# A change to a kernel

A Trainium2 kernel in raw Bass. Each change is traced through the code before it is run; then its result is given, and at the end why.

## The inputs

From the reference program:

~~~python
kernel_name = 'mk_adaln_attn_ffn_d1_seqx_r8_9083c5'
~~~

The reference program's inputs, by name, type and shape:

~~~text
x: float32 [64, 32, 128]
cond_1024: float32 [64, 128]
mask_Bx1x1xS_ff0: float32 [64, 1, 1, 32]
L0_cond_c_attn_w: float32 [128, 384]
L0_cond_c_attn_b: float32 [384]
L0_cond_c_proj_w: float32 [128, 128]
L0_cond_c_proj_b: float32 [128]
L0_cond_uk_w: float32 [128, 128]
L0_cond_uk_b: float32 [128]
L0_cond_uv_w: float32 [128, 128]
L0_cond_uv_b: float32 [128]
L0_attn_q_proj_w: float32 [128, 128]
L0_attn_k_proj_w: float32 [128, 128]
L0_attn_v_proj_w: float32 [128, 128]
L0_attn_b_proj_w: float32 [4, 128]
L0_attn_q_conv_w: float32 [128, 4]
L0_attn_k_conv_w: float32 [128, 4]
L0_attn_v_conv_w: float32 [128, 4]
L0_attn_fir_short_w: float32 [4, 32, 7]
L0_attn_fir_long_w: float32 [4, 32, 31]
L0_attn_alpha: float32 [4, 1]
L0_attn_gmix_w1: float32 [256, 128]
L0_attn_gmix_b1: float32 [256]
L0_attn_gmix_w2: float32 [16, 256]
L0_attn_gmix_b2: float32 [16]
L0_attn_o_norm_w: float32 [32]
L0_attn_o_proj_w: float32 [128, 128]
L0_cond2_WQ_w: float32 [128, 1024]
L0_cond2_WQ_b: float32 [1024]
L0_cond2_WK_w: float32 [128, 1024]
L0_cond2_WK_b: float32 [1024]
L0_cond2_WV_w: float32 [128, 1024]
L0_cond2_WV_b: float32 [1024]
L0_cond2_WO_w: float32 [1024, 128]
L0_cond2_WO_b: float32 [128]
L0_ffn_router_w: float32 [8, 128]
L0_ffn_router_b: float32 [8]
L0_ffn_fc1_w: float32 [8, 512, 128]
L0_ffn_fc1_b: float32 [8, 512]
L0_ffn_fc2_w: float32 [8, 128, 512]
L0_ffn_fc2_b: float32 [8, 128]
L0_ffn_layer_scale: float32 [8, 128]
~~~

## The kernel

This version passes the check below. Parts that the changes do not touch are left out, as marked.

~~~python
import numpy as np
import concourse.bass as bass
from concourse import mybir
from contextlib import ExitStack
NB, L, D = 64, 32, 128
N = NB * L
P = 128
T = N // P
J = P // L
CH = 4
NC = N // CH
H1, D1 = 16, 8
G1 = 4
K1 = L + 1
H2, D2 = 4, 32
# ... lines 16 to 23 left out
TH, NH = T // 2, N // 2
# ... lines 25 to 32 left out
CONSTS = [("ident", P), ("hm2", H2), ("ones", P), ("before", P), ("hm4", G1), ("hmv", P), ("hm16", H1),
          ("jm4", J), ("c01", K1), ("nonc", K1), ("maskn", 64), ("maska", 64), ("band", K3), ("jm2", 2),
          ("rank", E), ("ebase", E), ("dummy", 2 * T), ("seg8", E * 8), ("seg4", E * 4), ("seg16", E * T), ("tok", T), ("empty", SP), ("slotix", 3)]
WEIGHTS = [("wqkv", 3 * D), ("cproj", D), ("ukT", D), ("uvT", D), ("condT", NB),
           ("bq1", 1), ("bk1", 1), ("ukb", 1), ("uvb", 1), ("cpb", 1), ("bv1r", D),
           ("qpT", D), ("kpT", D), ("vpT", D),
           ("bpT", H2), ("gw1T", 2 * D), ("gw2T", 2 * H1), ("opT", D), ("wq3", C3 * P), ("wk3", C3 * P),
           ("wv3", C3 * P), ("wo3", C3 * P), ("rwT", E),
           ("cwq", 4), ("cwk", 4), ("cwv", 4),
# ... lines 42 to 50 left out
def program(nc, xT, w, cst, mask, fc1, fc2, xscr, yscr, nscr, vscr, uscr, zscr, out):
# ... lines 52 to 56 left out
    with ctx:
# ... lines 58 to 73 left out
        def wt(name, a=0, b=None):
            o, n = wo[name]
            return W[:, o + a:o + (n if b is None else b)]
        def cs(name, a=0, b=None):
            o, n = co[name]
            return Cn[:, o + a:o + (n if b is None else b)]
# ... lines 80 to 86 left out
        ident = cs("ident")
        def br(at, n):
            return AR[:, AREA_A + at:AREA_A + at + n]
        def bank(i, cols=512, at=0):
            return PS[:, i, at:at + cols]
# ... lines 92 to 95 left out
        P1 = ar(7264, 1056).rearrange("p (r h k) -> p r h k", r=2, h=H1)
        Pn1 = ar(8320, 512)
        PT1 = ar(8832, 1024).rearrange("p (r g n) -> p r g n", r=2, g=G1)
        Vt1 = ar(9856, 512).rearrange("p (j c) -> p j c", j=J)
        Vx1 = ar(10368, 1024).rearrange("p (r j c) -> p r j c", r=2, j=J)
        Z1 = AR[0:64, 11392:13440].rearrange("p (t c) -> p t c", t=T)
        Mk = ar(13440, 528).rearrange("p (t k) -> p t k", t=T)
        aT1 = ar(13968, 256).rearrange("p (r n) -> p r n", r=2)
        Pie1 = ar(14224, 128).rearrange("p (r j h) -> p r j h", r=2, j=J)
        PiT1 = ar(14352, 256).rearrange("p (r n) -> p r n", r=2)
        Xr = ar(14608, 512).rearrange("p (j o n) -> p j o n", j=J, o=4)
        mx1 = small(2 * H1).rearrange("p (r h) -> p r h", r=2)
        sm1 = small(H1)
        rs1 = small(H1)
        vie = br(0, 1024).rearrange("p (b h) -> p b h", h=H1)
        Z2s = AR[0:64, AREA_A + 1024:AREA_A + 3072].rearrange("p (h c) -> p h c", h=H3)
# ... lines 112 to 118 stand in the diff
        OS = br(4384, NH).rearrange("p (t h c) -> p t h c", t=TH, h=H2)
        OT = br(5408, NH)
        VB = br(6432, NH).rearrange("p (h t c) -> p h t c", h=H2, t=TH)
        PN = br(6432, NH).rearrange("p (i k) -> p i k", i=L)
        U = br(7456, NH).rearrange("p (i c) -> p i c", i=L)
        prod = [br(8480 + NH * i, NH).rearrange("p (b l) -> p b l", b=NB // 2) for i in range(2)]
        DV = br(8480, 3 * NH).rearrange("p (t r c) -> p t r c", t=TH, r=3)
        DD = br(2240, NH).rearrange("p (t h c) -> p t h c", t=TH, h=H2)
        fs = br(10528, NH).rearrange("p (b l) -> p b l", b=NB // 2)
        GN = br(11552, 2048).rearrange("p (h t n) -> p h t n", h=H2, t=TH)
        tmpU = br(11552, 31 * L).rearrange("p (i c) -> p i c", i=31)
        tmpP = br(8480, 31 * (D2 - DS)).rearrange("p (i c) -> p i c", i=31)
        UT = br(12576, NH).rearrange("p (h t c) -> p h t c", h=H2, t=TH)
        GA = br(13600, 2048).rearrange("p (h t n) -> p h t n", h=H2, t=TH)
        BR = br(15648, 4096).rearrange("p (t r h c) -> p t r h c", t=TH, r=4, h=H2)
        beta, nk, nq, cf1, cf2 = (small(TH * H2).rearrange("p (h t) -> p h t", h=H2) for _ in range(5))
# ... lines 135 to 151 left out
        FW = br(0, 8192).rearrange("p (e s n) -> p e s n", e=E, s=2)
# ... lines 153 to 169 left out
        X1 = br(8192, N).rearrange("p (t c) -> p t c", t=T)
        YG = br(10240, 2 * N).rearrange("p (s t c) -> p s t c", s=2, t=T)
        RO = br(14336, N).rearrange("p (t c) -> p t c", t=T)
# ... lines 173 to 187 left out
        (b_pad, b_cv, b_silu, b_qm, b_qa, b_sq, b_coef, b_vb, b_gsc, b_vd, b_u0, b_nd, b_pn, b_solved, b_ud,
# ... lines 189 to 202 left out
        for half in range(2):
            USES += [(half, n, c) for n in "vkq" for c in range(2)] + [(half, n, 0) for n in ("vt0", "vt1", "beta", "nk", "nq")]
            USES += [(half, "gn", h) for h in range(H2)] + [(half, "ga", h) for h in range(H2)]
            USES += [(half, "g1", n) for n in range(4)] + [(half, "g2", 0)] + [(half, n, c) for n in ("fs", "fl") for c in range(2)]
            USES += [(half, "o", n) for n in range(4)] + [(half, "ot", c) for c in range(2)] + [(half, "op", c) for c in range(2)]
        def use(half, name, n=0):
            i = USES.index((half, name, n))
            return 6 + i % 2, b_full[i % 2], b_free[i % 2], i // 2 + 1
        def await_full(eng, *u):
            b, full, _, n = use(*u)
            eng.wait_ge(full, n)
            return b
        def await_freed(eng, *u):
            _, _, free, n = use(*u)
            eng.wait_ge(free, n)
        def freed(ins, *u):
            ins.then_inc(use(*u)[2], 1)
        @block.sync
        def _(sp):
# ... lines 222 to 233 left out
            def pairs(half):
                sp.wait_ge(b_vb, half + 1)
                sp.dma_start(vscr[half], br(6432, NH)).then_inc(b_vd, 16)
# ... lines 237 to 239 left out
                sp.wait_ge(b_gsc, H2 * (half + 1))
# ... lines 241 to 250 left out
                sp.dma_start(br(12576, NH), uscr[half]).then_inc(b_utm, 16)
# ... lines 252 to 259 left out
            for c in range(2):
                await_freed(sp, 1, "op", c)
# ... lines 262 to 279 left out
        def _(pool):
# ... lines 281 to 289 left out
            pool.tensor_tensor(vie, vimg[:, :].rearrange("p (b o) -> p b o", o=1).broadcast_to([P, NB, H1]),
                               cs("hm16").rearrange("p (o h) -> p o h", o=1).broadcast_to([P, NB, H1]), ALU.mult).then_inc(s_vie, 1)
            pool.wait_ge(s_am, 16 * J)
            pool.tensor_tensor(Mk[:, :, :], Mk[:, :, :], cs("nonc").rearrange("p (o k) -> p o k", o=1).broadcast_to([P, T, K1]), ALU.add).then_inc(s_mk, 1)
            hm4 = cs("hm4").rearrange("p (o h u) -> p o h u", o=1, u=1).broadcast_to([P, G1, 4, K1])
            def expand(t):
                if t % 4 == 0:
                    pool.wait_ge(s_k00, 16 * (t // 4 + 1))
                    pool.wait_ge(s_ksw, 16 * (t // 4 + 1))
                if t >= 2:
                    pool.wait_ge(a_s, t - 1)
                pool.tensor_tensor(Kx[:, t % 2], K0[:, :, t % TH, :].rearrange("p g (o k) -> p g o k", o=1).broadcast_to([P, G1, 4, K1]),
                                   hm4, ALU.mult).then_inc(a_kx, 1)
            def repeat(t):
                pool.wait_ge(s_x[t // 4], 16)
                if t >= 1:
                    pool.wait_ge(a_v, t)
                pool.tensor_copy(Xr, XT[:, t * P:(t + 1) * P].rearrange("p (j o n) -> p j o n", j=J, o=1).broadcast_to([P, J, 4, L])).then_inc(a_xr, 1)
            def shift(t):
                pool.wait_ge(a_mx, t + 1)
                pool.tensor_tensor(S2[:, t % 2], S2[:, t % 2], mx1[:, t % 2].rearrange("p (h o) -> p h o", o=1).broadcast_to([P, H1, K1]),
                                   ALU.subtract).then_inc(a_s3, 1)
            def values(t):
                pool.wait_ge(a_vt, t + 1)
                if t >= 2:
                    pool.wait_ge(a_pv, t - 1)
# ... lines 316 to 327 stand in the diff
                for i in range(1, 4):
                    pool.wait_ge(b_qm, 4 * half + i + 1)
                    if i > 1:
                        pool.wait_ge(b_qa, 3 * half + i - 1)
                    pool.tensor_tensor(qkv3[0], qkv3[0], prod[i % 2], ALU.add).then_inc(b_qa, 1)
            def v_scaled(half):
                pool.wait_ge(b_coef, half + 1)
                for c in range(2):
                    await_freed(pool, half, f"vt{c}")
                if half:
                    pool.wait_ge(b_solved, 2)
                pool.tensor_tensor(VB, BR[:, :, 2].rearrange("p t h c -> p h t c"),
                                   cf1.rearrange("p h (t o) -> p h t o", o=1).broadcast_to([P, H2, TH, D2]), ALU.mult).then_inc(b_vb, 1)
            def couplings(half):
                for h in range(H2):
                    await_freed(pool, half, "gn", h)
                    pool.tensor_tensor(GN[:, h], GN[:, h], cf2[:, h].rearrange("p (t o) -> p t o", o=1).broadcast_to([P, TH, 64]), ALU.mult).then_inc(b_gsc, 1)
            def short_sum(half, a, b):
                for lag in range(a, b):
                    pool.wait_ge(b_fm, 7 * half + lag + 1)
                    if lag > 1:
                        pool.wait_ge(b_fa, 6 * half + lag - 1)
                    pool.tensor_tensor(fs[:, :, lag:L], fs[:, :, lag:L], prod[lag % 2][:, :, 0:L - lag], ALU.add).then_inc(b_fa, 1)
# ... lines 351 to 368 left out
            def deviations(half):
                pool.wait_ge(b_st, half + 1)
                pool.wait_ge(b_solved, 2 * half + 2)
                for t in range(TH):
                    pool.tensor_tensor(DV[:, t].rearrange("p r (h c) -> p (r h) c", h=H2), BR[:, t, 0:3].rearrange("p r h c -> p (r h) c"),
                                       mu[:, t, 0:3].rearrange("p r (h o) -> p (r h) o", o=1).broadcast_to([P, 12, D2]), ALU.subtract).then_inc(b_dev, 1)
            def mix(half):
                pool.wait_ge(b_wts, half + 1)
                for g in range(2):
                    v = BR[:, 4 * g:4 * g + 4, 0:1]
                    pool.tensor_tensor(v.rearrange("p t r h c -> p t (r h) c"), v.rearrange("p t r h c -> p t (r h) c"),
                                       gate[:, 4 * g:4 * g + 4, 0:1].rearrange("p t r (h o) -> p t (r h) o", o=1).broadcast_to([P, 4, H2, D2]), ALU.mult).then_inc(b_mixp, 1)
            def zero3():
# ... lines 382 to 385 left out
                pool.tensor_copy(EZ[:, :, D], cs("empty")).then_inc(d_zt, 1)
                pool.tensor_copy(Y[:, :, D], cs("tok")).then_inc(c_zero, 1)
            def shift3(t):
                pool.wait_ge(c_mx, t + 1)
                pool.tensor_tensor(Sc, Sc, mx3.rearrange("p (h o) -> p h o", o=1).broadcast_to([P, H3, K3]), ALU.subtract).then_inc(c_s3, 1)
            def diag3(t):
                pool.wait_ge(c_ptc, t + 1)
                if t >= 1:
                    pool.wait_ge(c_pv, t)
                pool.tensor_tensor(PTd, PTc.rearrange("p (h o q) -> p h o q", h=H3, o=1).broadcast_to([P, H3, 2, L]),
                                   cs("jm2").rearrange("p (o i u) -> p o i u", o=1, u=1).broadcast_to([P, H3, 2, L]), ALU.mult).then_inc(c_ptd, 1)
            def tile3(t, pieces=()):
                if t >= 1:
                    diag3(t - 1)
                if t < T:
                    shift3(t)
                for piece in pieces:
                    piece(1)
            def scatter(s, a, b):
# ... lines 405 to 410 stand in the diff
                      (lambda h: short_sum(h, 5, 7), lambda h: solve(h, 0, 4)), (lambda h: solve(h, 4, 12),), (lambda h: solve(h, 12, L - 1),), (deviations,))
            for piece in PIECES[0]:
                piece(0)
            for i in range(1, TH - 1):
                tile1(TH + 1 + i, PIECES[i])
            tile1(T)
            for piece in PIECES[-1]:
                piece(0)
            mix(0)
            zero3()
            for t in range(TH):
                tile3(t, PIECES[t])
            mix(1)
            for t in range(TH, T + 1):
                tile3(t)
                for k, (a, b) in enumerate(ROUTES[:2]):
                    at = a + 2 * (t - b - 4) if k == 0 else a + 2 * (t - T)
                    if a <= at < b:
# ... lines 429 to 448 left out
        def _(pe):
            mm = pe.matmul
            def q_proj(n):
                pe.wait_ge(s_x[n], 16)
                mm(bank(n if n < 2 else 6), wt("wqkv", 0, D), XT[:, n * NC:(n + 1) * NC], start=True, stop=True).then_inc(s_qp, 1)
            def k_proj(n):
                mm(bank(2 + n if n < 2 else 7), wt("wqkv", D, 2 * D), XT[:, n * NC:(n + 1) * NC], start=True, stop=True).then_inc(s_kp, 1)
            pe.wait_ge(s_w, 16)
            mm(bank(4, NB), wt("ukT"), wt("condT"), start=True, stop=True)
            mm(bank(4, NB, NB), wt("uvT"), wt("condT"), start=True, stop=True).then_inc(s_img, 1)
# ... lines 459 to 462 left out
            for t in range(T):
                if t % 4 == 0 and t >= 8:
                    pe.wait_ge(s_z1, t // 4 - 1)
                ins = mm(PS[0:64, 6 + (t // 4) % 2, (t % 4) * P:(t % 4 + 1) * P], vie[:, J * t:J * t + J, :], wt("cproj"), start=True, stop=True)
                if t % 4 == 3:
                    ins.then_inc(s_z1p, 1)
            def image_values():
                pe.wait_ge(s_wb, 16)
                pe.wait_ge(s_z1, 4)
                for i, name in enumerate(("wk3", "wv3")):
                    for c in range(C3):
                        ins = mm(bank(6 + i, NB, NB * c), wt(name, c * P, (c + 1) * P), wt("condT"), start=True, stop=True)
                ins.then_inc(s_ak, 1)
            def image_output(r):
# ... lines 477 to 479 left out
                for i in range(8):
                    h = 8 * r + i
                    o = 64 * (h % 2)
                    ins = mm(PS[0:64, 6 + (h % 2), (i // 2) * P:(i // 2 + 1) * P], av3[o:o + 64, (h // 2) * NB:(h // 2 + 1) * NB],
                             wt("wo3", (h // 2) * P, (h // 2 + 1) * P)[o:o + 64], start=True, stop=True)
                ins.then_inc(s_z2p, 1)
            def scores(t):
# ... lines 487 to 492 left out
                for g in range(G1):
                    ins = mm(PS[:, g // 2, (g % 2) * 132:(g % 2 + 1) * 132], Qd[:, g, (t % TH) * P:(t % TH + 1) * P],
                             Kx[:, t % 2, g].rearrange("p h k -> p (h k)"), start=True, stop=True)
                ins.then_inc(a_s, 1)
            def v_rows(t):
# ... lines 498 to 502 left out
                for j in range(J):
                    ins = mm(PS[:, 3, j * P:(j + 1) * P], Xr[:, j].rearrange("p o n -> p (o n)"),
# ... lines 505 to 515 left out
            def weigh(t):
# ... lines 517 to 520 left out
                for j in range(J):
                    for g in range(G1):
                        ins = mm(PS[32 * g:32 * g + 32, 5, 32 * j:32 * j + 32], Vx1[:, t % 2, j, 32 * g:32 * g + 32],
                                 PT1[:, t % 2, g, 32 * j:32 * j + 32], start=True, stop=True)
                ins.then_inc(a_pv, 1)
            def project(t):
                pe.wait_ge(a_at, t + 1)
                mm(PS[:, 4, P:2 * P], Z1[:, t, :], PiT1[0:64, t % 2], start=True, stop=False)
                mm(PS[:, 4, P:2 * P], wt("cproj"), aT1[:, t % 2], start=False, stop=True).then_inc(a_h, 1)
# ... lines 530 to 549 left out
            def take(half, name, n=0):
                b, _, free, count = use(half, name, n)
                if count > 1:
                    pe.wait_ge(free, count - 1)
                return b
            def filled(ins, half, name, n=0):
                ins.then_inc(use(half, name, n)[1], 1)
            def proj(half):
# ... lines 558 to 560 left out
                for i, name in ((2, "v"), (1, "k"), (0, "q")):
                    for c in range(2):
                        n = 2 * half + c
                        pe.wait_ge(a_hs, 4 * n + 4)
                        b = take(half, name, c)
                        filled(mm(bank(b), wt(name + "pT"), hT[:, n * NC:(n + 1) * NC], start=True, stop=True), half, name, c)
            def v_turn(half):
                pe.wait_ge(b_silu, 3 * half + 1)
                for c in range(2):
                    b = take(half, f"vt{c}")
                    for i in range(4):
                        t = 4 * c + i
                        ins = pe.transpose(bank(b, P, i * P), qkv[2][:, t * P:(t + 1) * P], ident)
                    filled(ins, half, f"vt{c}")
                b = take(half, "beta")
                for t in range(TH):
# ... lines 577 to 589 stand in the diff
                    for t in range(TH):
                        for f in range(2):
                            c0 = t * P + 64 * f
                            ins = mm(PS[64 * f:64 * f + 64, b, 64 * t:64 * t + 64], lhs[32 * h:32 * h + 32, c0:c0 + 64],
# ... lines 594 to 600 stand in the diff
            def gates(half):
                for n in range(4):
                    m, c = n // 2, n % 2
                    b = take(half, "g1", n)
                    filled(mm(bank(b), wt("gw1T", m * P, (m + 1) * P), hT[:, (2 * half + c) * NC:(2 * half + c + 1) * NC], start=True, stop=True), half, "g1", n)
                for n in (2, 3):
                    await_freed(pe, half, "g1", n)
                b = take(half, "g2")
                for t in range(TH):
                    for m in range(2):
                        ins = mm(bank(b, H1, H1 * t), g1T[:, m, t * P:(t + 1) * P], wt("gw2T", m * H1, (m + 1) * H1), start=(m == 0), stop=(m == 1))
                filled(ins, half, "g2")
            def filters_turn(half):
                for name, x, done, n in (("fs", fs, b_fa, 6 * half + 6), ("fl", fl, b_fl, half + 1)):
                    pe.wait_ge(done, n)
                    for c in range(2):
                        b = take(half, name, c)
# ... lines 618 to 620 left out
                        filled(ins, half, name, c)
            def read_out(half):
                pe.wait_ge(b_utm, 16 * (half + 1))
                for n in range(4):
                    c, f = n // 2, n % 2
                    b = take(half, "o", n)
                    for i in range(4):
                        for h in range(H2):
                            ins = mm(PS[64 * f:64 * f + 64, b, i * P + 32 * h:i * P + 32 * h + 32], GA[64 * f:64 * f + 64, h, 4 * c + i, :],
                                     UT[64 * f:64 * f + 64, h, 4 * c + i, :], start=True, stop=True)
                    filled(ins, half, "o", n)
            def out_proj(half):
                for c in range(2):
                    pe.wait_ge(b_on, 2 * half + c + 1)
                    b = take(half, "ot", c)
                    for i in range(4):
                        ins = pe.transpose(bank(b, P, i * P), O[:, 4 * c + i].rearrange("p h c -> p (h c)"), ident)
                    filled(ins, half, "ot", c)
                for c in range(2):
                    await_freed(pe, half, "ot", c)
                    b = take(half, "op", c)
                    filled(mm(bank(b), wt("opT"), OT[:, c * NC:(c + 1) * NC], start=True, stop=True), half, "op", c)
            def proj3(t, name, done):
                x = XT[:, t * P:(t + 1) * P]
                for c in range(C3):
                    if name == "wk3" and c % 4 == 0:
                        pe.wait_ge(c_qs, 2 * t + 1 + c // 4)
                    ins = mm(PS[:, c // 4, (c % 4) * P:(c % 4 + 1) * P], wt(name, c * P, (c + 1) * P), x, start=True, stop=True)
# ... lines 649 to 655 left out
            def weigh3(t):
# ... lines 657 to 662 left out
                for f in range(2):
                    for h in range(H3):
                        o = 64 * (h % 2)
                        ins = mm(PS[o:o + 64, 4 + f, (h // 2) * 64:(h // 2 + 1) * 64], kt3[64 * f:64 * f + 64, 64 * h:64 * h + 64],
# ... lines 667 to 673 left out
            def scores3(t):
# ... lines 675 to 677 left out
                for j in range(J):
                    for c in range(C3):
                        ins = mm(PS[32 * j:32 * j + 32, 2 + c // 4, (c % 4) * 68:(c % 4 + 1) * 68], qs[:, c, 32 * j:32 * j + 32],
                                 kx3[:, c, j].rearrange("p h k -> p (h k)"), start=True, stop=True)
                ins.then_inc(c_s, 1)
            def output3(t):
                pe.wait_ge(c_at, 2 * t + 2)
                mm(bank(4, P), Z2[:, t * P:(t + 1) * P], PiT3, start=True, stop=False)
                for c in range(C3):
                    ins = mm(bank(4, P), wt("wo3", c * P, (c + 1) * P), aT3[:, c, :], start=False, stop=(c == C3 - 1))
                ins.then_inc(c_y, 1)
            def turn3(t):
                pe.wait_ge(c_ys, t + 1)
                pe.transpose(bank(5, P), YT, ident)
                mm(bank(5, E, P), YT, wt("rwT"), start=True, stop=True).then_inc(c_yt, 1)
            def tile3(t, pieces=()):
                if t < T:
                    if t % (T // CH) == 0:
                        await_freed(pe, t // TH, "op", t // 4 % 2)
                    if t >= 1:
                        pe.wait_ge(c_ts, 2 * t)
                    proj3(t, "wq3", c_q)
                    proj3(t, "wk3", c_k)
                if t >= 1:
                    image3(t - 1)
                    weigh3(t - 1)
                if t < T:
                    keys3(t)
                    scores3(t)
                for piece in pieces:
                    piece(1)
                if t >= 1:
                    output3(t - 1)
                    turn3(t - 1)
            image_values()
            for t in range(TH):
# ... lines 714 to 720 stand in the diff
                piece(0)
            for i in range(1, TH - 1):
                tile1(TH + 1 + i, PIECES[i])
            for t in range(T, T + 2):
                tile1(t)
            read_out(0)
            out_proj(0)
            pe.wait_ge(s_z2, 16)
            for t in range(TH):
                tile3(t, PIECES[t] if t < TH - 1 else ())
            read_out(1)
            out_proj(1)
            def count(k, s, a, b):
                pe.wait_ge(d_oh, k + 1)
                ohf = OH[:, s, a:b].rearrange("p t e -> p (t e)")
                bk, c0 = (1 if s else 6), a * E
                mm(bank(bk, (b - a) * E, c0), cs("before"), ohf, start=True, stop=True)
                mm(bank(bk, (b - a) * E, c0 + T * E), cs("ones"), ohf, start=True, stop=True).then_inc(d_cum, 1)
# ... lines 739 to 754 left out
            def rows_in(e):
# ... lines 756 to 758 left out
                for s, (a, b) in enumerate(RPARTS):
                    ins = pe.transpose(bank(0, b - a, a), XG[0:b - a, e % 2, s, 0:D], cs("ident")[0:b - a, 0:b - a])
                ins.then_inc(d_xt, 1)
            def hidden(e):
                pe.wait_ge(d_xts, e + 1)
                for m in range(HC):
                    if e:
                        pe.wait_ge(d_f1s, HC * (e - 1) + m + 1)
                    mm(bank(1 + m, CAP), FW[:, e, 0, m * P:(m + 1) * P], XGT[:, e % 2], start=True, stop=True).then_inc(d_f1, 1)
            def result(e):
                if e:
                    pe.wait_ge(d_ye, e)
                for m in range(HC):
                    pe.wait_ge(d_f1s, HC * e + m + 1)
                    ins = mm(bank(5, CAP), FW[:, e, 1, m * P:(m + 1) * P], GH[:, e % 2, m], start=(m == 0), stop=(m == HC - 1))
# ... lines 774 to 791 left out
        def _(act):
# ... lines 793 to 812 left out
            def turned(t):
# ... lines 814 to 816 left out
                A(PT1[:, t % 2].rearrange("p g n -> p (g n)"), bank(2), ACT.Copy).then_inc(a_pt, 1)
                if t >= 2:
                    act.wait_ge(a_h, t - 1)
                A(PiT1[0:64, t % 2], PS[0:64, 4, 0:P], ACT.Copy).then_inc(a_pt, 1)
            def weighed(t):
                act.wait_ge(a_pv, t + 1)
                A(aT1[:, t % 2], bank(5, P), ACT.Copy).then_inc(a_at, 1)
# ... lines 824 to 827 left out
                if 1 <= t <= T:
                    softexp(t - 1)
                for piece in pieces:
                    piece(0)
                if t >= 2:
                    weighed(t - 2)
                    projected(t - 2)
                if 1 <= t <= T:
                    turned(t - 1)
                if t in (5, 8):
                    k_swizzle(2 if t == 5 else 3)
            def out_of_bank(dst, src, *u, func=ACT.Copy, **kw):
                freed(A(dst, src, func, **kw), *u)
            def inputs(half):
                act.wait_ge(b_pad, half + 1)
                for i, name in ((2, "v"), (1, "k"), (0, "q")):
# ... lines 844 to 849 stand in the diff
                for c in range(2):
                    b = await_full(act, half, f"vt{c}")
                    freed(A(BR[:, 4 * c:4 * c + 4, 2].rearrange("p t h c -> p t (h c)"), bank(b).rearrange("p (t n) -> p t n", n=P), ACT.Copy), half, f"vt{c}")
                act.wait_ge(b_cv, 2 * half + 2)
# ... lines 854 to 874 stand in the diff
                        act.wait_ge(b_fa, 6 * half + lag - 2)
                    if lag:
                        A(prod[lag % 2][:, :, 0:L - lag], qkv3[2][:, :, 0:L - lag], ACT.Copy, scale=wt("firs", 6 - lag, 7 - lag)).then_inc(b_fm, 1)
                    else:
                        A(fs, qkv3[2], ACT.Copy, scale=wt("firs", 6, 7)).then_inc(b_fm, 1)
            def gelus(half):
                for n in range(4):
                    m, c = n // 2, n % 2
                    b = await_full(act, half, "g1", n)
                    freed(A(g1T[:, m, c * NC:(c + 1) * NC], bank(b), ACT.Gelu, bias=wt("gb1", m, m + 1)), half, "g1", n)
                b = await_full(act, half, "g2")
                freed(A(gate.rearrange("p t r h -> p (t r h)"), bank(b, TH * H1), ACT.Copy), half, "g2")
            def rows_out(half):
                for r, name in ((0, "fs"), (1, "fl")):
                    for c in range(2):
                        b = await_full(act, half, name, c)
                        freed(A(BR[:, 4 * c:4 * c + 4, r].rearrange("p t h c -> p t (h c)"), bank(b).rearrange("p (t n) -> p t n", n=P), ACT.Copy), half, name, c)
            def variances(half):
                for t in range(TH):
                    act.wait_ge(b_dev, TH * half + t + 1)
                    A(DV[:, t], DV[:, t], ACT.Square).then_inc(b_dsq, 1)
            def delta_variance(half):
                for g in range(2):
                    act.wait_ge(b_dd, 2 * half + g + 1)
                    A(DD[:, 4 * g:4 * g + 4], DD[:, 4 * g:4 * g + 4], ACT.Square).then_inc(b_ddsq, 1)
                act.wait_ge(b_std, half + 1)
                A(sd, sd, ACT.Sqrt, scale=1.0 / (D2 - 1)).then_inc(b_stds, 1)
# ... lines 902 to 904 left out
            def finish(half):
                for g in range(2):
                    act.wait_ge(b_mix, 2 * half + g + 1)
                    A(OS[:, 4 * g:4 * g + 4], O[:, 4 * g:4 * g + 4], ACT.Square).then_inc(b_osq, 1)
                act.wait_ge(b_ors, 2 * half + 1)
                A(oms, oms, ACT.Sqrt).then_inc(b_ors, 1)
                for c in range(2):
                    b = await_full(act, half, "ot", c)
                    freed(A(OT[:, c * NC:(c + 1) * NC], bank(b), ACT.Copy, scale=wt("onw")), half, "ot", c)
# ... lines 914 to 925 left out
            def image3s(t):
                act.wait_ge(c_pit, t + 1)
                A(PiT3, PS[0:64, 4, 0:P], ACT.Copy).then_inc(c_pits, 1)
            def keys3s(t):
                act.wait_ge(c_t, t + 1)
                for i in range(2):
                    A(kt3[:, 512 * i:512 * i + 512], bank(i), ACT.Copy).then_inc(c_ts, 1)
            def weighed3(t):
                act.wait_ge(c_pv, t + 1)
                for f in range(2):
                    A(aT3[:, :, 64 * f:64 * f + 64], bank(4 + f).rearrange("p (c n) -> p c n", c=C3), ACT.Copy).then_inc(c_at, 1)
            def out3(t):
# ... lines 938 to 940 left out
                A(Y[:, t, 0:D], bank(5, P), ACT.Copy).then_inc(c_ytm, 1)
# ... lines 942 to 966 left out
            for i in range(4):
                act.wait_ge(s_z1p, i + 1)
                A(Z1[:, 4 * i:4 * i + 4, :].rearrange("p t c -> p (t c)"), PS[0:64, 6 + i % 2, :], ACT.Copy).then_inc(s_z1, 1)
            act.wait_ge(s_wb, 16)
            act.wait_ge(s_ak, 1)
            for c in range(C3):
                A(ak3[:, c * NB:(c + 1) * NB], bank(6, NB, NB * c), ACT.Identity, bias=wt("bk3", c, c + 1))
            for c in range(C3):
                ins = A(av3[:, c * NB:(c + 1) * NB], bank(7, NB, NB * c), ACT.Identity, bias=wt("bv3", c, c + 1))
            ins.then_inc(s_ak3, 2)
            for t in range(TH):
                tile1(t)
                if t in (1, 3):
                    r = t // 2
                    act.wait_ge(s_z2p, r + 1)
# ... lines 982 to 988 stand in the diff
            for piece in PIECES[0]:
                piece(0)
            for i in range(1, TH - 1):
                tile1(TH + 1 + i, PIECES[i])
            for t in range(T, T + 2):
                tile1(t)
            for rest in (variances, delta_variance, gate_exp, finish):
                rest(0)
            for t in range(TH):
                tile3(t, PIECES[t] if t < TH - 1 else ())
            for rest in (variances, delta_variance, gate_exp, finish):
                rest(1)
            for t in range(TH, T + 1):
                tile3(t)
                for k, (a, b) in enumerate(ROUTES):
# ... lines 1004 to 1011 left out
        def _(dve):
            chain = [0]
            def link(ins):
                chain[0] += 1
                ins.then_inc(ch_v, 1)
                dve.wait_ge(ch_v, chain[0])
# ... lines 1018 to 1034 left out
            def mask1(t):
                dve.wait_ge(a_s, t + 1)
                for i in range(2):
                    dve.scalar_tensor_tensor(out=S2[:, t % 2, 8 * i:8 * i + 8, :], in0=PS[:, i, 0:264].rearrange("p (h k) -> p h k", h=8),
                                             scalar=float(1.0 / np.sqrt(np.float32(D1))),
                                             in1=cs("c01").rearrange("p (o k) -> p o k", o=1).broadcast_to([P, 8, K1]),
# ... lines 1041 to 1050 left out
            def norm1(t):
                dve.wait_ge(a_p, t + 1)
                link(dve.tensor_reduce(sm1, P1[:, t % 2], AX.X, ALU.add))
                link(dve.reciprocal(rs1, sm1))
# ... lines 1055 to 1059 left out
                dve.tensor_tensor(Pie1[:, t % 2], sm1.rearrange("p (o h) -> p o h", o=1).broadcast_to([P, J, H1]),
                                  cs("jm4").rearrange("p (j o) -> p j o", o=1).broadcast_to([P, J, H1]), ALU.mult).then_inc(a_pie, 1)
# ... lines 1062 to 1069 left out
                    q_swizzle(2 if t == 5 else 3)
                for piece in pieces:
                    piece(0)
                if 1 <= t <= T:
                    norm1(t - 1)
            def convolve(half, i, name):
                for c in range(2):
                    await_freed(dve, half, name, c)
                y = qkv3[i]
                link(dve.tensor_scalar(y, pre[i][:, :, 0:L], wt("cw" + name, 0, 1), None, ALU.mult))
                for k in range(1, 4):
                    ins = dve.scalar_tensor_tensor(out=y, in0=pre[i][:, :, k:k + L], scalar=wt("cw" + name, k, k + 1), in1=y, op0=ALU.mult, op1=ALU.add)
                    if k < 3:
                        link(ins)
                ins.then_inc(b_cv, 1)
# ... lines 1085 to 1093 stand in the diff
            def couple(half, name, lag=None):
                G, m = (GN, "maskn") if name == "gn" else (GA, "maska")
                for h in range(H2):
                    b = await_full(dve, half, name, h)
                    freed(dve.tensor_tensor(G[:, h], bank(b).rearrange("p (t n) -> p t n", n=64),
                                            cs(m).rearrange("p (o n) -> p o n", o=1).broadcast_to([P, TH, 64]), ALU.mult), half, name, h)
                    if lag:
                        long_filter(half, lag + 2 * h, lag + 2 * h + 2)
            def long_filter(half, a, b):
                v = qkv3[2]
                if a == 0:
                    dve.wait_ge(b_silu, 3 * half + 1)
                    link(dve.tensor_scalar(fl, v, wt("firl", 30, 31), None, ALU.mult))
                for lag in range(max(a, 1), b):
                    ins = dve.scalar_tensor_tensor(out=fl[:, :, lag:L], in0=v[:, :, 0:L - lag], scalar=wt("firl", 30 - lag, 31 - lag),
                                                   in1=fl[:, :, lag:L], op0=ALU.mult, op1=ALU.add)
# ... lines 1110 to 1113 left out
            def gate_in(half):
                await_freed(dve, half, "g2")
# ... lines 1116 to 1127 left out
                        link(ins)
                    else:
                        ins.then_inc(b_solved, 1)
            def stats(half):
                for name in ("fs", "fl"):
                    for c in range(2):
                        await_freed(dve, half, name, c)
                for g in range(2):
                    t = slice(4 * g, 4 * g + 4)
                    x = BR[:, t, 0:3].rearrange("p t r h c -> p t (r h) c")
                    dve.tensor_reduce(bmx[:, t, 0:3].rearrange("p t r h -> p t (r h)"), x, AX.X, ALU.max)
                    link(dve.tensor_reduce(mu[:, t, 0:3].rearrange("p t r h -> p t (r h)"), x, AX.X, ALU.add))
                dve.tensor_scalar(mu[:, :, 0:3], mu[:, :, 0:3], 1.0 / D2, None, ALU.mult).then_inc(b_st, 1)
            def spreads(half):
                dve.wait_ge(b_dsq, TH * (half + 1))
                for g in range(2):
# ... lines 1144 to 1149 stand in the diff
                    o = slice(64 * f, 64 * f + 64)
                    freed(dve.tensor_tensor(BR[o, 4 * c:4 * c + 4, 3], PS[o, b, :].rearrange("p (t h c) -> p t h c", t=4, h=H2),
                                            nq[o, :, 4 * c:4 * c + 4].rearrange("p h (t u) -> p t h u", u=1).broadcast_to([64, 4, H2, D2]), ALU.mult), half, "o", n)
                for n in range(2, 4):
                    await_freed(dve, half, "o", n)
                for g in range(2):
                    t = slice(4 * g, 4 * g + 4)
                    link(dve.tensor_reduce(mu[:, t, 3], BR[:, t, 3], AX.X, ALU.add))
                    link(dve.tensor_scalar(mu[:, t, 3], mu[:, t, 3], 1.0 / D2, None, ALU.mult))
                    dve.tensor_tensor(DD[:, t], BR[:, t, 3], mu[:, t, 3].rearrange("p t (h o) -> p t h o", o=1).broadcast_to([P, 4, H2, D2]),
                                      ALU.subtract).then_inc(b_dd, 1)
                link(dve.tensor_reduce(bmx[:, :, 3], BR[:, :, 3], AX.X, ALU.max))
            def mixture(half):
                for g in range(2):
                    dve.wait_ge(b_ddsq, 2 * half + g + 1)
                    ins = dve.tensor_reduce(sd[:, 4 * g:4 * g + 4, 3], DD[:, 4 * g:4 * g + 4], AX.X, ALU.add)
# ... lines 1166 to 1170 left out
                al = wt("alphar").rearrange("p (o u h) -> p o u h", o=1, u=1).broadcast_to([P, TH, 4, H2])
# ... lines 1172 to 1174 left out
                bc = lambda x: x.rearrange("p t (o h) -> p t o h", o=1).broadcast_to([P, TH, 4, H2])
                dve.tensor_tensor(gate, gate, bc(lmx), ALU.subtract).then_inc(b_ee, 1)
            def mixed(half):
                bc = lambda x: x.rearrange("p t (o h) -> p t o h", o=1).broadcast_to([P, TH, 4, H2])
                dve.wait_ge(b_exp, half + 1)
                link(dve.tensor_reduce(lmx, gate.rearrange("p t r h -> p t h r"), AX.X, ALU.add))
                link(dve.reciprocal(lmx, lmx))
                dve.tensor_tensor(gate, gate, bc(lmx), ALU.mult).then_inc(b_wts, 1)
                dve.wait_ge(b_wts, half + 1)
                for g in range(2):
                    t = slice(4 * g, 4 * g + 4)
                    for r in (1, 2, 3):
                        ins = dve.tensor_tensor(BR[:, t, r], BR[:, t, r], gate[:, t, r].rearrange("p t (h o) -> p t h o", o=1).broadcast_to([P, 4, H2, D2]), ALU.mult)
# ... lines 1188 to 1192 left out
            def normalise(half):
# ... lines 1194 to 1199 left out
                link(dve.reciprocal(oms, oms))
                for c in range(2):
                    dve.tensor_tensor(O[:, 4 * c:4 * c + 4], O[:, 4 * c:4 * c + 4],
                                      oms[:, 4 * c:4 * c + 4].rearrange("p t (h o) -> p t h o", o=1).broadcast_to([P, 4, H2, D2]), ALU.mult).then_inc(b_on, 1)
            def residual(half):
                for c in range(2):
                    b = await_full(dve, half, "op", c)
                    n = 2 * half + c
                    freed(dve.tensor_tensor(XT[:, n * NC:(n + 1) * NC], XT[:, n * NC:(n + 1) * NC], bank(b), ALU.add), half, "op", c)
# ... lines 1209 to 1219 left out
            def mask3(t):
# ... lines 1221 to 1223 left out
                for i in range(2):
                    dve.scalar_tensor_tensor(out=Sc[:, 8 * i:8 * i + 8, :], in0=PS[:, 2 + i, 0:272].rearrange("p (h k) -> p h k", h=8), scalar=1.0 / 8.0,
                                             in1=cs("band").rearrange("p (o k) -> p o k", o=1).broadcast_to([P, 8, K3]), op0=ALU.mult, op1=ALU.add).then_inc(c_s1, 1)
                dve.wait_ge(c_s1, 2 * t + 2)
                dve.tensor_reduce(mx3, Sc, AX.X, ALU.max).then_inc(c_mx, 1)
            def norm3(t):
                dve.wait_ge(c_p, t + 1)
                link(dve.tensor_reduce(sm3, P3, AX.X, ALU.add))
                link(dve.reciprocal(rs3, sm3))
# ... lines 1233 to 1237 left out
                dve.tensor_tensor(Pie3, sm3.rearrange("p (o h) -> p o h", o=1).broadcast_to([P, J, H3]),
                                  cs("jm4").rearrange("p (j o) -> p j o", o=1).broadcast_to([P, J, H3]), ALU.mult).then_inc(c_pie, 1)
# ... lines 1240 to 1277 left out
            PIECES = {3: (coefficients, lambda h: couple(h, "gn", 20),), 4: (lambda h: couple(h, "ga"),), 7: (stats, gate_in, delta_stats, spreads)}
# ... lines 1279 to 1283 left out
            for i in range(1, TH - 1):
                tile1(TH + 1 + i, PIECES.get(i, ()), INSIDE[i])
# ... lines 1286 to 1288 left out
            for piece in PIECES[TH - 1]:
# ... lines 1290 to 1293 left out
            for t in range(TH):
                tile3(t, PIECES.get(t, ()) if t < TH - 1 else (), INSIDE[t], BETWEEN[t])
            for piece in PIECES[TH - 1]:
# ... lines 1297 to 1304 left out
            def picks(k, a, b):
                rk = cs("rank").rearrange("p (o e) -> p o e", o=1).broadcast_to([P, b - a, E])
# ... lines 1307 to 1309 left out
                link(dve.reciprocal(m, m))
# ... lines 1311 to 1321 left out
                link(dve.reciprocal(m, m))
# ... lines 1323 to 1327 left out
            def place(k, s, a, b):
# ... lines 1329 to 1334 left out
                link(dve.tensor_tensor_scan(out=rn, data0=cs(f"seg{n}"), data1=tt, initial=0.0, op0=ALU.mult, op1=ALU.add))
# ... lines 1336 to 1344 left out
                link(dve.tensor_tensor(pt, OH[:, s, a:b], cs("ebase").rearrange("p (o e) -> p o e", o=1).broadcast_to([P, n, E]), ALU.mult))
# ... lines 1346 to 1351 left out
                link(dve.tensor_tensor(sidx[:, u], pown[:, u], cs("dummy", s * T + a, s * T + b), ALU.mult))
# ... lines 1353 to 1375 left out
            def rows_in(e):
# ... lines 1377 to 1381 left out
                link(dve.tensor_scalar(g, cs("slotix"), carry[:, e:e + 1], float(N), ALU.is_ge, ALU.mult))
# ... lines 1383 to 1410 left out
def constants():
# ... lines 1412 to 1416 left out
    c["hm2"] = p[:, None] // D2 == np.arange(H2)[None]
# ... lines 1418 to 1444 left out
def kernel(**inputs):
    import concourse.bacc as bacc
    from concourse.bass_utils import run_bass_kernel_spmd
    i = {k: np.asarray(v) for k, v in inputs.items()}
    col = lambda a: a.reshape(-1, P).T
    row = lambda a: np.broadcast_to(a.reshape(1, -1), (P, a.size))
    order = lambda a: a.reshape(4, H2, -1)[[0, 1, 3, 2]].reshape(a.shape)
    A, G, S, F = "L0_cond_", "L0_attn_", "L0_cond2_", "L0_ffn_"
    w = {
# ... lines 1454 to 1460 left out
        "cpb": col(i[A + "c_proj_b"]), "cwq": i[G + "q_conv_w"], "cwk": i[G + "k_conv_w"], "cwv": i[G + "v_conv_w"],
        "firs": i[G + "fir_short_w"].reshape(P, -1), "firl": i[G + "fir_long_w"].reshape(P, -1), "gb1": col(i[G + "gmix_b1"]),
        "onw": np.tile(i[G + "o_norm_w"], H2).reshape(P, 1), "bq3": col(i[S + "WQ_b"]), "bk3": col(i[S + "WK_b"]), "bv3": col(i[S + "WV_b"]),
# ... lines 1464 to 1485 left out
~~~

## The check

Each version is built for the chip and then run in the instruction-level simulator with its race detector on. The run must end, and the outputs must be finite and agree with the reference within bounds. A version can fail by a data race, a semaphore race, a deadlock, NaN or inf, wrong values, a read of memory that it has not written, or a refusal by the build. The simulator fills memory that was never written with NaN and refuses most reads of bytes that still belong to an earlier tile. The race detector takes semaphore waits and drains, with what follows from them, as order. Queue order serves between TensorE's matmuls and transposes, except in the row-tile case below; on another engine it does not order a compute instruction's write after an earlier compute instruction's read, whatever the distance. It also counts as data races, when nothing orders them, two engines on one PSUM bank and 32-partition quadrant, reads included; two matmuls from different row tiles of one tiling mode into one bank and quadrant; and two Pool instructions in which different Q7 cores both read or both write the same 16 partitions, the cores being counted from each operand's start partition. A wait on an engine's compute instruction covers its earlier compute instructions. Most reads of SBUF or PSUM bytes last written under another tensor's name are refused, padding included.

## Change 1, to the kernel above

~~~diff
--- before.py
+++ after.py
@@ -112,7 +112,7 @@
         pre = [br(1120 * i, 1120).rearrange("p (b l) -> p b l", b=NB // 2) for i in range(3)]
         qkv = [br(3360 + NH * i, NH) for i in range(3)]
         qkv3 = [x.rearrange("p (b l) -> p b l", b=NB // 2) for x in qkv]
-        sqr = [br(0, NH), br(NH, NH)]
+        sqr = [br(0, NH), br(1120, NH)]
         g1T = br(0, 2 * NH).rearrange("p (m n) -> p m n", m=2)
         fl = br(2240, NH).rearrange("p (b l) -> p b l", b=NB // 2)
         O = br(3360, NH).rearrange("p (t h c) -> p t h c", t=TH, h=H2)
@@ -316,12 +316,12 @@
                 pool.tensor_tensor(Vx1[:, t % 2], Vt1, cs("hmv").rearrange("p (o c) -> p o c", o=1).broadcast_to([P, J, P]),
                                    ALU.mult).then_inc(a_vx, 1)
             def tile1(t, pieces=()):
-                if t < T:
-                    expand(t)
-                    repeat(t)
                 if 1 <= t <= T:
                     shift(t - 1)
                     values(t - 1)
+                if t < T - 1:
+                    expand(t + 1)
+                    repeat(t + 1)
                 for piece in pieces:
                     piece(0)
             def q_sum(half):
@@ -405,6 +405,8 @@
                 for t in range(a, b):
                     pool.indirect_dma_start(out=xscr, out_offset=bass.IndirectOffsetOnAxis(ap=sI[:, s * T + t:s * T + t + 1], axis=0),
                                             in_=Y[:, t, :], in_offset=None).then_inc(d_sc, 16)
+            expand(0)
+            repeat(0)
             for t in range(TH + 2):
                 tile1(t)
             PIECES = ((), (q_sum,), (lambda h: short_sum(h, 1, 3),), (v_scaled, couplings, lambda h: short_sum(h, 3, 5)),
@@ -577,13 +579,13 @@
                     n = TH * half + t
                     ins = mm(bank(b, H2, H2 * t), hT[:, n * P:(n + 1) * P], wt("bpT"), start=True, stop=True)
                 filled(ins, half, "beta")
-            def norms(half):
-                for i, name in ((1, "nk"), (0, "nq")):
-                    pe.wait_ge(b_sq, 2 * half + 2 - i)
-                    b = take(half, name)
-                    for t in range(TH):
-                        ins = mm(bank(b, H2, H2 * t), sqr[i][:, t * P:(t + 1) * P], cs("hm2"), start=True, stop=True)
-                    filled(ins, half, name)
+            def norms(half, i):
+                name = "nk" if i else "nq"
+                pe.wait_ge(b_sq, 2 * half + 2 - i)
+                b = take(half, name)
+                for t in range(TH):
+                    ins = mm(bank(b, H2, H2 * t), sqr[i][:, t * P:(t + 1) * P], cs("hm2"), start=True, stop=True)
+                filled(ins, half, name)
             def gram(half, name, lhs, rhs):
                 for h in range(H2):
                     b = take(half, name, h)
@@ -594,7 +596,6 @@
                                      rhs[32 * h:32 * h + 32, c0:c0 + 64], start=True, stop=True)
                     filled(ins, half, name, h)
             def couplings(half):
-                pe.wait_ge(b_silu, 3 * half + 3)
                 gram(half, "gn", qkv[1], qkv[1])
             def readings(half):
                 gram(half, "ga", qkv[1], qkv[0])
@@ -714,7 +715,7 @@
                 tile1(t)
                 if t in (1, 3):
                     image_output(t // 2)
-            PIECES = ((proj,), (v_turn,), (norms,), (couplings,), (readings,), (gates, filters_turn), (), (read_out,))
+            PIECES = ((proj,), (v_turn,), (lambda h: norms(h, 1),), (lambda h: norms(h, 0), couplings), (readings,), (gates, filters_turn), (), (read_out,))
             for t in range(TH, TH + 2):
                 tile1(t)
             for piece in PIECES[0]:
@@ -844,6 +845,11 @@
                     for c in range(2):
                         b = await_full(act, half, name, c)
                         out_of_bank(pre[i][:, 16 * c:16 * c + 16, 3:PADW], bank(b).rearrange("p (b l) -> p b l", l=L), half, name, c)
+            def q_taps(half, a, b):
+                for i in range(a, b):
+                    if i >= 3:
+                        act.wait_ge(b_qa, 3 * half + i - 2)
+                    A(prod[i % 2] if i else qkv3[0], pre[0][:, :, i:i + L], ACT.Copy, scale=wt("cwq", i, i + 1)).then_inc(b_qm, 1)
             def v_rows_out(half):
                 act.wait_ge(b_cv, 2 * half + 1)
                 A(qkv[2], qkv[2], ACT.Silu).then_inc(b_silu, 1)
@@ -854,21 +860,22 @@
                 A(qkv[1], qkv[1], ACT.Silu).then_inc(b_silu, 1)
                 for c in range(2):
                     await_freed(act, half, "q", c)
-                for i in range(4):
-                    if i >= 3:
-                        act.wait_ge(b_qa, 3 * half + i - 2)
-                    A(prod[i % 2] if i else qkv3[0], pre[0][:, :, i:i + L], ACT.Copy, scale=wt("cwq", i, i + 1)).then_inc(b_qm, 1)
-                act.wait_ge(b_qa, 3 * half + 3)
-                A(qkv[0], qkv[0], ACT.Silu).then_inc(b_silu, 1)
+                q_taps(half, 0, 3)
+                act.wait_ge(b_silu, 3 * half + 2)
+                A(sqr[1], qkv[1], ACT.Square).then_inc(b_sq, 1)
+            def q_rest(half):
+                q_taps(half, 3, 4)
                 b = await_full(act, half, "beta")
                 freed(A(beta, bank(b, TH * H2).rearrange("p (t h) -> p h t", h=H2), ACT.Sigmoid), half, "beta")
-            def squares(half):
+                norm_out(half, "nk", nk)
+                act.wait_ge(b_qa, 3 * half + 3)
+                act.wait_ge(b_qm, 4 * half + 4)
+                A(qkv[0], qkv[0], ACT.Silu).then_inc(b_silu, 1)
                 act.wait_ge(b_silu, 3 * half + 3)
-                A(sqr[1], qkv[1], ACT.Square).then_inc(b_sq, 1)
                 A(sqr[0], qkv[0], ACT.Square).then_inc(b_sq, 1)
-                for name, x in (("nk", nk), ("nq", nq)):
-                    b = await_full(act, half, name)
-                    freed(A(x, bank(b, TH * H2).rearrange("p (t h) -> p h t", h=H2), ACT.Sqrt), half, name)
+            def norm_out(half, name, x):
+                b = await_full(act, half, name)
+                freed(A(x, bank(b, TH * H2).rearrange("p (t h) -> p h t", h=H2), ACT.Sqrt), half, name)
             def short_taps(half, a, b):
                 for lag in range(a, b):
                     if lag >= 3:
@@ -982,7 +989,7 @@
                     for o in range(2):
                         ins = A(Z2s[:, 8 * r + o:8 * r + 8:2, :], PS[0:64, 6 + o, :].rearrange("p (h c) -> p h c", c=P), ACT.Copy)
                     ins.then_inc(s_z2s, 1)
-            PIECES = ((inputs,), (v_rows_out,), (squares, lambda h: short_taps(h, 0, 3)), (lambda h: short_taps(h, 3, 5),),
+            PIECES = ((inputs,), (v_rows_out,), (q_rest, lambda h: short_taps(h, 0, 3)), (lambda h: norm_out(h, "nq", nq), lambda h: short_taps(h, 3, 5)),
                       (lambda h: short_taps(h, 5, 7),), (gelus, rows_out), (), (variances,))
             for t in range(TH, TH + 2):
                 tile1(t)
@@ -1085,9 +1092,8 @@
             def zero_pads(half):
                 dve.memset(br(0, 3360).rearrange("p (b l) -> p b l", l=PADW)[:, :, 0:3], 0.0).then_inc(b_pad, 1)
             def coefficients(half):
-                for name in ("beta", "nk", "nq"):
+                for name in ("beta", "nk"):
                     await_freed(dve, half, name)
-                dve.reciprocal(nq, nq)
                 link(dve.reciprocal(nk, nk))
                 link(dve.tensor_tensor(cf1, beta, nk, ALU.mult))
                 dve.tensor_tensor(cf2, cf1, nk, ALU.mult).then_inc(b_coef, 1)
@@ -1144,6 +1150,8 @@
                     t = slice(4 * g, 4 * g + 4)
                     dve.tensor_reduce(sd[:, t, 0:3].rearrange("p t r h -> p t (r h)"), DV[:, t].rearrange("p t r (h c) -> p t (r h) c", h=H2), AX.X, ALU.add)
             def delta_stats(half):
+                await_freed(dve, half, "nq")
+                link(dve.reciprocal(nq, nq))
                 for n in range(4):
                     c, f = n // 2, n % 2
                     b = await_full(dve, half, "o", n)
~~~

### Trace

1. Inventory in diff order.
 - `sqr` hunk: the second square buffer moves from area columns 1024..2048 to 1120..2144.
 - Pool `tile1` hunk: `shift`/`values` now come first, then `expand(t + 1)` and `repeat(t + 1)`. Semaphores a_kx, a_xr, a_s, a_v, a_mx, s_k00, s_ksw, among others.
 - Pool prologue: `expand(0)`, `repeat(0)` before the loop.
 - PE `norms(half, i)`: one name per call, waiting on b_sq; banks 6/7 through `take`.
 - PE `couplings`: loses its wait on b_silu.
 - PE PIECES: nk at slot 2, nq with couplings at slot 3.
 - ACT `q_taps`: the tap loop made callable over a range.
 - ACT `v_rows_out`: taps 0..2 plus the square of k. `q_rest`: tap 3, beta, nk, q's Silu and its square. `norm_out`: one Sqrt.
 - ACT PIECES: `q_rest` in slot 2, nq's `norm_out` in slot 3.
 - DVE `coefficients`: drops nq. `delta_stats` takes nq's wait and reciprocal.

2. Constants: N = 64*32 = 2048, T = 16, TH = 8, NH = 1024. The padded inputs are `pre[i] = br(1120 * i, 1120)`, so pre[0] is 0..1120, pre[1] is 1120..2240, pre[2] is 2240..3360.

3. Why does sqr[1] move? k's square is now written while tap 3 must still read pre[0]. The old range 1024..2048 would have hit pre[0]'s last 96 columns. The new range 1120..2144 lies in pre[1], whose reader is the DVE convolution of k. ACT has `act.wait_ge(b_cv, 2 * half + 2)` before k's Silu, so those reads are finished. `fl` begins at 2240, clear of it. g1T (0..2048) is written in `gelus`, after ACT has awaited nk and nq full, which follows the PE reads of both squares. No conflict.

4. sqr[0] sits over pre[0], whose last reader is tap 3. `act.wait_ge(b_qm, 4 * half + 4)` stands before q's Silu and hence before the square. The Silu also waits for b_qa 3*half+3. Both writes are covered.

5. PE: is `qkv[1]` ordered for `gram` without the b_silu wait? `norms(h, 0)` runs just before it and waits for b_sq 2*half+2. That is the second Square, which ACT issues after `act.wait_ge(b_silu, 3 * half + 3)`. For readings, `qkv[0]` is complete by the same wait. This holds.

6. Bank turns, half 0: beta is index 8 (bank 6), nk 9 (bank 7), nq 10 (bank 6), gn0 11 (bank 7), gn1 12 (bank 6). nq needs beta freed, gn0 needs nk freed, and `q_rest` frees both. gn1 needs nq freed, done by `norm_out` in ACT slot 3. The USES order is still the order of taking.

7. DVE: `delta_stats` awaits nq's release and links the reciprocal before the BR multiply reads nq. cf1 and cf2 use only beta and nk. Nothing is lost.

8. Pool tile order, first trips. Before the loop, `expand(0)` and `repeat(0)` run. Trip 0: `expand(1)` needs no a_s; `repeat(1)` waits a_v >= 1, which is v_rows(0) and needs only Xr from `repeat(0)` on this queue. Trip 1: `shift(0)`, `values(0)`, then `expand(2)` waits a_s >= 1, given by scores(0). Trip 7: `expand(8)` needs s_k00 and s_ksw >= 48; DVE issues `q_swizzle(2)` in t = 5, and ACT issues `k_swizzle(2)` at the end of t = 5. Trip 11: `expand(12)` needs 64 of both; `q_swizzle(3)` and `k_swizzle(3)` are at t = 8. Trip 14 makes tile 15, and trips 15 and 16 make none. Every tile is made once.

9. Now the cross-engine position of the taps. Pool: `PIECES = ((), (q_sum,), ...` with `tile1(TH + 1 + i, PIECES[i])`, so q_sum(0) ends trip t = 10. It runs i = 1, 2, 3 with `pool.wait_ge(b_qm, 4 * half + i + 1)`: thresholds 2, 3, 4. Who gives b_qm its fourth count?

10. ACT slot 1 (t = 10) issues taps 0, 1, 2: b_qm = 3. The fourth is `q_taps(half, 3, 4)` in `q_rest`, slot 2, which is ACT's t = 11. In ACT's `tile1` the printed order is `softexp(t - 1)` and then `for piece in pieces: piece(0)`. So tap 3 is issued after softexp(10).

11. What does softexp(10) need? Its body is left out. The printed neighbours fix its role: Pool's `shift` subtracts the row maximum from S2[:, t % 2] in place and increments a_s3; DVE's `norm1` waits a_p and sums P1. The exponential between them must read the shifted S2, so it must follow shift(10), with a_s3 at 11; an unordered read would have been a race in the passing kernel.

12. Where is shift(10)? In Pool's `tile1(11)`, at its head, hence after all of `tile1(10)` including q_sum(0). The hunk puts shift first within a trip, but the pieces of trip 10 still precede trip 11's shift on the same queue.

13. The cycle: Pool in q_sum(0), i = 3, waits for b_qm >= 4; the fourth b_qm comes from ACT tap 3; ACT stands at softexp(10), waiting for shift(10); shift(10) is behind q_sum(0) on Pool. Could tap 3 get ahead of softexp? ScalarE's queue is strict FIFO in the Trainium skill's PSUM page, so no. Could another instruction raise b_qm? The only printed increment is in `q_taps`. Before the change all four taps lay in ACT slot 1, alongside q_sum, so the wait could be met.

14. Does ACT reach the end of its trip 10? After the pieces come weighed(8), projected(8) and turned(9), which rest on shift(9) and values(9), both at the head of Pool's trip 10. So both engines do arrive at the cycle. Tap 2 goes to prod[0] and needs no b_qa wait under `if i >= 3`, so ACT does not stop sooner.

15. Weighing: the buffer move, bank turns and PE waits hold. The fault is the split of the taps across slots 1 and 2 while q_sum stays whole in Pool's slot 1. It depends on program order alone, so every schedule meets it, in the first half. The only unseen link is softexp's wait, which the data flow demands. No race in the printed lines comes earlier. The forecast is a hang, with Pool at b_qm >= 4 and ACT at softexp(10).

Verdict before the run: it deadlocks (chance of passing: 5 in 100).

### Result

The version deadlocked.

~~~text
DeadlockException: Deadlock detected!
simulate(): machine quiescent with 16 timeline(s) still parked — deadlock:
  Core 0: PL waits for ACT, ACT waits for PL.
  Core 0: PL is stuck at I-307 (EventSemaphore, just before kernel.py:332): b_qm (Sem153) is 3 and must be >= 4. ACT I-4768 (Activation, kernel.py:852) would add 1, but comes 3 instructions after I-4765, where ACT is stuck; 4 more instructions would add to it.
  Core 0: ACT is stuck at I-4765 (EventSemaphore, just before kernel.py:813): a_s3 (Sem130) is 10 and must be >= 11. PL I-310 (TensorTensor, kernel.py:310) would add 1, but comes 2 instructions after I-307, where PL is stuck; 5 more instructions would add to it.
  Core 0: SP is stuck at I-64 (DMACopy, kernel.py:236): b_vb (Sem157) is 0 and must be >= 1. PL I-339 (TensorTensor, kernel.py:339) would add 1, but comes 19 instructions after I-307, where PL is stuck; 1 more instruction would add to it.
  Core 0: PE is stuck at I-1576 (Matmult, kernel.py:530): a_at (Sem141) is 9 and must be >= 10. ACT I-4782 (Activation, kernel.py:824) would add 1, but comes 
~~~

## Trying a fix

Step 13 names this cycle: PL holds b_qm at 3 of 4 in `q_sum`, ACT holds a_s3 at 10 of 11 before tap 3. The third sum must follow `shift(10)`, so `q_sum` splits as the taps did. Shared `PIECES` mends half 1; the PE line is cut.

~~~diff
--- before.py
+++ after.py
@@ -320,11 +320,14 @@
                     shift(t - 1)
                     values(t - 1)
+                early = 1 if t == TH + 3 else 0
+                for piece in pieces[:early]:
+                    piece(0)
                 if t < T - 1:
                     expand(t + 1)
                     repeat(t + 1)
-                for piece in pieces:
+                for piece in pieces[early:]:
                     piece(0)
-            def q_sum(half):
-                for i in range(1, 4):
+            def q_sum(half, a, b):
+                for i in range(a, b):
                     pool.wait_ge(b_qm, 4 * half + i + 1)
                     if i > 1:
@@ -410,5 +413,5 @@
             for t in range(TH + 2):
                 tile1(t)
-            PIECES = ((), (q_sum,), (lambda h: short_sum(h, 1, 3),), (v_scaled, couplings, lambda h: short_sum(h, 3, 5)),
+            PIECES = ((), (lambda h: q_sum(h, 1, 3),), (lambda h: q_sum(h, 3, 4), lambda h: short_sum(h, 1, 3)), (v_scaled, couplings, lambda h: short_sum(h, 3, 5)),
                       (lambda h: short_sum(h, 5, 7), lambda h: solve(h, 0, 4)), (lambda h: solve(h, 4, 12),), (lambda h: solve(h, 12, L - 1),), (deviations,))
             for piece in PIECES[0]:
~~~

Slot 1 now needs only b_qm 3, which ACT gives there. In trip 11 Pool passes `shift(10)` and `values(10)`, then adds tap 3 before `repeat(12)`, so q's Silu never depends on `v_rows(11)`, whose place on PE is unseen. The b_qa total stays three per half. The risk is a hidden fault in slot 3, where gn1 needs nq freed by ACT after `softexp(11)`, or in half 1's unseen order; the printed waits show no cycle. Chance of passing: 80 in 100.

The patched version passed the check.

The run confirms, in the check though not on a chip, that the split and `early` together end the deadlock. The failing run stopped in the first half, so a deadlock in half 1 was not shown. In the reported cycle PL waits for `b_qm`, which ACT raises, and ACT waits for `a_s3`, which PL raises; neither engine holds back the count that it waits for itself. The split alone breaks that cycle, since the pieces of trip 11 already follow `shift(10)`. `early` puts the third sum ahead of `expand(12)` and `repeat(12)`, which stay in trip 11. Whether it is needed rests on PE's `tile1`, which is left out. Without it, a `v_rows(11)` queued behind `project(9)`, where the message shows PE stuck, would close another cycle, since ACT issues `weighed(9)` only after trip 11's pieces. "Never" is unproven: `norm_out(half, "nk", nk)` precedes q's Silu and waits for PE's `norms(h, 1)`, whose place against `v_rows(11)` is unseen. Slot 1 also waits for `b_qa` at i = 2, which Pool's own sum for i = 1 raises.

## Why change 1 failed

Each engine meets its waits in program order, so an increment placed behind a wait cannot help to satisfy it. The rule comes from the code and the message. Before the change all four taps stood in `v_rows_out`, in the same trip as `q_sum`. A chip would be harmed too, since the Trainium skill's hang page lists unsatisfiable semaphore waits as a cause of hangs (not run).

The trace in hindsight. Steps 9 to 13 decided it and hold, with step 12 placing shift(10) behind q_sum(0). Step 11 inferred softexp's wait from its neighbours, the body being left out, and the message confirms it. Step 14's claim that ACT finishes trip 10 agrees with where ACT is stuck. The edits of steps 3 to 7, on the moved square buffer, the dropped wait and the bank turns, are kept in the patched version, which passes with them together; none was tested alone.

To carry over. When a producer's increments are split between two pieces of a software pipeline, recount each consumer's waits per trip, and check whether the later increment sits behind a wait that, directly or through other engines, needs something the consumer's engine issues only after its own wait.
